# A change to a kernel

A Trainium2 kernel in raw Bass. Each change is traced through the code before it is run; then its result is given, and at the end why.

## The inputs

From the reference program:

~~~python
kernel_name = 'mk_adaln_d1_jaxref_r8_02bd31'
~~~

The reference program's inputs, by name, type and shape:

~~~text
L0_attn_x: float32 [8, 512, 128]
L0_attn_Wq: float32 [128, 128]
L0_attn_Wk: float32 [128, 128]
L0_attn_Wv: float32 [128, 256]
L0_attn_Wg: float32 [128, 256]
L0_attn_gk_w1: float32 [128, 16]
L0_attn_gk_w2: float32 [16, 128]
L0_attn_gk_b: float32 [128]
L0_attn_Wo: float32 [256, 128]
L0_attn_rms_w: float32 [64]
L0_ffn_router_w: float32 [8, 128]
L0_ffn_w1: float32 [8, 512, 128]
L0_ffn_w2: float32 [8, 128, 512]
L0_c: float32 [8, 128]
L0_wmod: float32 [128, 768]
~~~

## The kernel

This version passes the check below. Parts that the changes do not touch are left out, as marked.

~~~python
from contextlib import ExitStack
import numpy as np
import concourse.bass as bass
from concourse import mybir
F32 = mybir.dt.float32
F32R = mybir.dt.float32r
I32, U32 = mybir.dt.int32, mybir.dt.uint32
ALU = mybir.AluOpType
ACT = mybir.ActivationFunctionType
AX = mybir.AxisListType
P = 128
B, T, D = 8, 512, 128
H, HK, HV = 4, 32, 64
DK, DV = H * HK, H * HV
LR = 16
C = T // P
SUB = 32
NS = P // SUB
E, HID = 8, 512
KH = HID // P
# ... lines 21 to 25 left out
N = B * T
TOP = 2
BT = 256
BH = BT // P
REG = N + BT
SPARE = E * REG
# ... lines 32 to 38 stand in the diff
RW = D + 2
def build_program(nc, x, cT, wmod, wq, wk, wvg, gk_w1, gk_w2, gk_b, wo, rms_w, rwT, w1T, w2T, out):
    rows_dram = nc.dram_tensor("expert_rows", (ROWS, RW), F32, kind="Internal").ap()
    y_dram = nc.dram_tensor("expert_out", (TOP * N, D), F32, kind="Internal").ap()
    with ExitStack() as ctx:
        def sb(name, shape, dt=F32):
            return ctx.enter_context(nc.sbuf_tensor(name, shape, dt))
# ... lines 46 to 51 left out
        Id = sb("Id", [P, P])
        X = sb("X", [P, B, C, D])
        GBr = sb("GBr", [P, B, D])
        Count = sb("Count", [P, C + 1, E])
        PadP = sb("PadP", [P, 1])
# ... lines 57 to 66 stand in the diff
        Wvg = sa("Wvg", [P, 2 * DV])
        W1k, W2k = sa("W1k", [P, LR]), sa("W2k", [LR, DK])
        Gb = sa("Gb", [P, 1])
        Wo = sa("Wo", [P, 2, D])
# ... lines 71 to 74 left out
        Ones = sa("Ones", [P, P])
# ... lines 76 to 80 left out
        RegE = sa("RegE", [P, E])
        Jn = sa("Jn", [P, NBLK])
# ... lines 83 to 86 left out
        Rows = [sa(f"Rows{u}", [P, 4, D]) for u in range(2)]
        St6 = sa("St6", [P, 2, C, 6])
        Pad = sa("Pad", [P, 1])
        MV = sa("MV", [P, 2, C, 2])
        LnV, Rstd = sa("LnV", [P, 2, C]), sa("Rstd", [P, 2, C])
# ... lines 92 to 100 stand in the diff
        Decay = sa("Decay", [P, C])
        KT = sa("KT", [P, C, NS, P])
        KE = sa("KE", [P, C, P])
        QE = sa("QE", [P, T])
        WoR = QE[:, 0:2 * D].rearrange("p (j d) -> p j d", j=2)
        QB = sa("QB", [P, H, T])
        QS = sa("QS", [P, T])
        VG = sa("VG", [P, C, DV])
        Sg = [sa(f"Sg{u}", [P, C, DV]) for u in range(2)]
        KEt = sa("KEt", [P, 3, P])
        PT = [sa(f"PT{i}", [P, H, P]) for i in range(2)]
        S = [sa(f"S{c}", [P, DV]) for c in range(3)]
        Stmp = sa("Stmp", [P, 2, DV])
        Sgn = Stmp[:].rearrange("p a v -> p (a v)").rearrange("p (j d) -> p j d", j=4)
        O = sa("O", [P, C, DV])
# ... lines 116 to 122 stand in the diff
        Rk = sa("Rk", [P, 2, C, E, E])
        Sm = sa("Sm", [P, 4, C, E])
        Sel = sa("Sel", [P, C, E])
        Sel2 = sa("Sel2", [P, TOP, C, E])
        Pick = sa("Pick", [P, 2, TOP, C, E])
        Slot = sa("Slot", [P, TOP, C])
        SlotI = [sa(f"SlotI{u}", [P, TOP, C], U32) for u in range(2)]
# ... lines 130 to 149 stand in the diff
                 "ket sc_ps pt ds_ps s_tmp s_st o_ps o_sb sq ms lnms rms onrm ogat at_ps at_g x2 bn2 mv2 lnv2 rstd2 "
# ... lines 151 to 157 stand in the diff
            if isinstance(value, int) and value <= 0:
                return
            eng.wait_ge(s[name], value)
        block = ctx.enter_context(nc.Block())
        def last(b):
            return isinstance(b, int) and b == B - 1
        def output_gate(eng, ops, b, u):
            wait(eng, "o_sb", 2 * b + 2)
            wait(eng, "sq", b + 1)
            wait(eng, "vg", C * b + C)
# ... lines 168 to 174 stand in the diff
            ops.tensor_tensor(H2[:], H2[:], Rows[u][:, 2:3, :].to_broadcast([P, C, D]), ALU.mult).then_inc(s["h2"], 1)
            wait(eng, "h2", 2 * b + 1)
# ... lines 177 to 183 stand in the diff
            def turn(t, parity):
                for name, k in steps:
                    if not isinstance(t, int) or 0 <= t + k < B:
                        piece[name](t + k, (parity + k) % 2)
            first = max(behind + START, 2 - ahead)
            pairs = (B - 1 - ahead - first) // 2
            for t in range(-ahead, first):
                turn(t, t % 2)
# ... lines 192 to 199 stand in the diff
                    a(j + 2, (r + 2) % RING, turn + (r + 2) // RING)
# ... lines 201 to 215 stand in the diff
        def result(eng, ops, b, n, names):
            added, scaled, done = names
            eng.wait_ge(s[f"y_in{b}"], 16 * TOP)
            ops.tensor_tensor(Y[:, b, 0, :, :], Y[:, b, 0, :, :], Y[:, b, 1, :, :], ALU.add).then_inc(s[added], 1)
# ... lines 220 to 224 left out
        def _(sp):
# ... lines 226 to 238 left out
            sp.dma_start(W2[:], w2T.rearrange("p e (k d) -> p e k d", k=KH)).then_inc(s["w2_in"], 16)
            with sp.Fori(0, E - 1) as e:
                wait(sp, "w_lo", e + 1)
                sp.dma_start(Stage[:, 0, :], w1T[:, bass.ds(e + 1, 1), :].rearrange("p o n -> p (o n)")).then_inc(s["stage"], 16)
# ... lines 243 to 271 stand in the diff
            yv = y_dram.rearrange("(k b c p) d -> p b k c d", p=P, c=C, b=B)
            for b in range(B):
                for k in range(TOP):
                    sp.dma_start(Y[:, b, k, :, :], yv[:, b, k, :, :]).then_inc(s[f"y_in{b}"], 16)
# ... lines 276 to 284 left out
        def _(pool):
# ... lines 286 to 317 left out
                nc.gpsimd.tensor_tensor(PadP[:], Id[:, 0:1], Id[:, 0:1], ALU.mult).then_inc(s["held"], 1)
# ... lines 319 to 330 left out
                nc.gpsimd.tensor_tensor(W1[:, b, 1, :], Stage[:, 0, :], W1[:, b, 0, :].bitcast(F32), ALU.subtract).then_inc(s["w_lo"], 1)
            def gate_output(b, u):
                if not last(b):
                    output_gate(pool, nc.gpsimd, b, u)
            def project(b, u):
                if not last(b):
                    add_attention(pool, nc.gpsimd, b)
            def rows(b, u):
# ... lines 339 to 345 stand in the diff
                wait(pool, "w01", b + 1)
                carry_wait()
                for k in range(TOP):
                    for c in range(C):
# ... lines 350 to 369 stand in the diff
        @block.scalar
        def _(act):
            nc.scalar.preload_act_table_set("natural_log_exp_and_others")
# ... lines 373 to 388 left out
            def norm1(b, u):
                rstd(b, 0, "mv1", "lnv1", "rstd1")
            def norm2(b, u):
                rstd(b, 1, "mv2", "lnv2", "rstd2")
            def transpose(b, u):
                wait(act, "cols", 2)
                wait(act, "xT1", b + 1)
                nc.scalar.activation(HT[:], psT[:], ACT.Identity, scale=Cols[:, 1, bass.ds(b, 1)],
# ... lines 397 to 403 stand in the diff
                nc.scalar.mul(Q[:], pjB[:], float(HK ** -0.5)).then_inc(s["q_sb"], 1)
            def gates(b, u):
                wait(act, "gl_ps", b + 1)
                wait(act, "cum", b)
                nc.scalar.activation(GL[:], pjA[:], ACT.Identity, bias=Gb[:]).then_inc(s["gl_sb"], 1)
            def keys_copy(b, u):
# ... lines 410 to 468 left out
            def gb_rows(b, u):
                wait(act, "rows_fin", b + 1)
                nc.scalar.copy(GBr[:, b, :], Rows[u][:, 3, :]).then_inc(s["gb_row"], 1)
            def rms(b, u):
                wait(act, "ms", b + 1)
                nc.scalar.activation(Ms[:, 1, :], Ms[:, 0, :], ACT.Ln, scale=1.0 / HV, bias=EpsC[:]).then_inc(s["lnms"], 1)
                wait(act, "lnms", b + 1)
# ... lines 476 to 502 stand in the diff
                    wait(act, "h_ps", j * HB + (n + 1))
                    if n == 0:
                        wait(act, "y_ps", j - 1)
                    nc.scalar.activation(G[r % 2][:, k, :], psH[r % 2][n][:].rearrange("p (k t) -> p k t", k=KB),
                                         ACT.Gelu).then_inc(s["gelu"], 1)
# ... lines 508 to 515 stand in the diff
            dve.wait_ge(s["silu_act"], 3)
            v.scalar_tensor_tensor(SC[:, 3, :], CT[:], 0.0, SC[:, 2, :], ALU.min, ALU.subtract).then_inc(s["silu_dve"], 1)
            dve.wait_ge(s["silu_act"], 4)
            v.tensor_tensor(SilC[:], CT[:], SC[:, 3, :], ALU.mult).then_inc(s["silu_dve"], 1)
# ... lines 520 to 559 left out
                v.scalar_tensor_tensor(GL[:], GL[:], 0.0, Ln1[:], ALU.min, ALU.subtract).then_inc(s["g16"], 1)
# ... lines 561 to 599 left out
            def scores(b, u):
                wait(dve, "rows_ps", b)
                v.tensor_copy(SilB[:], SilC[:, bass.ds(b, 1)].to_broadcast([P, P])).then_inc(s["silu_b"], 1)
            def state(b, u):
# ... lines 604 to 609 stand in the diff
                for c in (1, 2):
                    wait(dve, "s_tmp", 2 * b + c)
                    wait(dve, "s_st", 3 * b + c)
                    v.scalar_tensor_tensor(S[c][:], S[c - 1][:], Decay[:, c:c + 1], Stmp[:, c - 1, :],
                                           ALU.mult, ALU.add).then_inc(s["s_st"], 1)
            def output(b, u):
# ... lines 616 to 630 left out
            def rms_norm(b, u):
# ... lines 632 to 634 left out
                wait(dve, "rms", b + 1)
                v.tensor_tensor(O[:].rearrange("p c (h v) -> p (c h) v", h=H), O[:].rearrange("p c (h v) -> p (c h) v", h=H),
                                Ms[:, 1, :].rearrange("p (n o) -> p n o", o=1).to_broadcast([P, C * H, HV]), ALU.mult).then_inc(s["onrm"], 1)
            def project(b, u):
# ... lines 639 to 645 stand in the diff
            def rows(b, u):
                wait(dve, f"scat{u}", (b - u) * (16 * TOP * C // 2))
                v.tensor_copy(HR[u][:, :, :, D:D + 1].rearrange("p k c o -> p k (c o)").bitcast(I32), Place[:, b, :, :]).then_inc(s["row_id"], 1)
            def logits(b, u):
# ... lines 650 to 652 left out
            def logits_copy(b, u):
# ... lines 654 to 661 left out
                v.tensor_reduce(R1[:, 0, :], LG[:], axis=AX.X, op=ALU.max).then_inc(s["route"], 1)
# ... lines 663 to 665 left out
                v.tensor_tensor(rk[1], rk[1], bf, ALU.mult).then_inc(s["route"], 1)
# ... lines 667 to 670 left out
                v.tensor_tensor(rk[0], rk[0], rk[1], ALU.add).then_inc(s["route"], 1)
# ... lines 672 to 690 left out
                v.tensor_reduce(R1[:, 1, :], Sm[:, 1, :, :], axis=AX.X, op=ALU.add).then_inc(s["route"], 1)
# ... lines 692 to 702 left out
                v.tensor_tensor(pick[0], sel2, flat(Sm[:, 3, :, :]), ALU.mult).then_inc(s["route"], 1)
# ... lines 704 to 707 left out
            def slots(b, u):
# ... lines 709 to 713 left out
                v.tensor_tensor(Sm[:, 0, :, :], psT[:, 2 * C * E:3 * C * E].rearrange("p (c e) -> p c e", c=C),
                                RegE[:].rearrange("p (o e) -> p o e", o=1).to_broadcast([P, C, E]), ALU.add).then_inc(s["slot"], 1)
                wait(dve, "slot", b + 1)
                v.tensor_tensor(pick[1], sel2, flat(Sm[:, 0, :, :]), ALU.mult).then_inc(s["route"], 1)
                wait(dve, "route", 9 * b + 8)
# ... lines 719 to 761 stand in the diff
                                    min_val=0, max_val=E - 1)
                v.tensor_copy(W1b[r % 2][:], W1[:, bass.ds(at, 1), :, :].rearrange("p o a n -> p (o a) n")).then_inc(s["w1_b"], 1)
                wait(dve, "xt_ps", j + 1)
# ... lines 765 to 778 stand in the diff
        @block.tensor
        def _(pe):
            mm = nc.tensor.matmul
            pe.wait_ge(s["wmod_in"], 16)
            pe.wait_ge(s["silu_dve"], 2)
            for j in range(2):
                ins = mm(psT[:, j * B:(j + 1) * B], Wmod[:, j * D:(j + 1) * D], SilC[:], start=True, stop=True)
# ... lines 786 to 788 left out
            def transpose(b, u):
                wait(pe, "xhat1", C * b + C)
                wait(pe, "rows", b)
                for c in range(C):
                    ins = nc.tensor.transpose(psT[:, c * P:(c + 1) * P], Xh[:, c, :], Id[:])
                ins.then_inc(s["xT1"], 1)
            def query(b, u):
                pe.wait_ge(s["proj_in"], 96)
                wait(pe, "hT", b + 1)
                wait(pe, "vg", C * b)
                mm(pjA[0:LR, :], W1k[:], HT[:], start=True, stop=True).then_inc(s["uT_ps"], 1)
            def query_q(b, u):
# ... lines 801 to 807 stand in the diff
            def values(b, u, c):
                if c == 0:
# ... lines 810 to 841 left out
            def scores(b, u):
                wait(pe, "ktil", (NS + 1) * b + NS + 1)
                wait(pe, "s_tmp", 2 * b)
                for c in range(3):
                    ins = nc.tensor.transpose(psK[:, c * P:(c + 1) * P], KE[:, c, :], Id[:])
                ins.then_inc(s["ket_ps"], 1)
# ... lines 848 to 853 stand in the diff
                wait(pe, "vg", C * b + C)
                for c in range(3):
                    ds = psD[:, c * DV:(c + 1) * DV] if c < 2 else psK[:, 0:DV]
                    ins = mm(ds, KEt[:, c, :], VG[:, c, 0:DV], start=True, stop=True)
                ins.then_inc(s["ds_ps"], 1)
# ... lines 859 to 865 stand in the diff
            def project(b, u):
                wait(pe, "wo_fin", 1)
                wait(pe, "oT", 2 * b + 2)
                wait(pe, "o_sb", 2 * b + 2)
                for c in range(C):
                    for j in range(2):
                        ins = mm(psO[:, c * P:(c + 1) * P], OT[:, j, c * P:(c + 1) * P], Wo[:, j, :],
                                 start=(j == 0), stop=(j == 1))
                ins.then_inc(s["at_ps"], 1)
            def logits(b, u):
# ... lines 876 to 879 left out
                for c in range(C):
                    ins = nc.tensor.transpose(psT[:, c * P:(c + 1) * P], H2[:, c, :], Id[:])
                ins.then_inc(s["xT2"], 1)
            def logits_mm(b, u):
                wait(pe, "h2T", b + 1)
                wait(pe, "attn_in", 64)
                for c in range(C):
                    ins = mm(psT[:, c * E:(c + 1) * E], H2T[:, c * P:(c + 1) * P], Rw[:], start=True, stop=True)
                ins.then_inc(s["lg_ps"], 1)
# ... lines 889 to 923 stand in the diff
                wait(pe, "w1_b", j + 1)
                wait(pe, "gelu", (j - 1) * HB)
                for n in range(HB):
                    for i in range(KB):
                        k = n * KB + i
                        o = psH[r % 2][n][:, i * BT:(i + 1) * BT]
                        w1 = [W1b[r % 2][:, part, k * P:(k + 1) * P] for part in range(2)]
                        mm(o, w1[0], XThi[r % 2][:], start=True, stop=False)
                        mm(o, w1[0], XTlo[r % 2][:], start=False, stop=False)
                        ins = mm(o, w1[1], XThi[r % 2][:], start=False, stop=True)
# ... lines 934 to 948 stand in the diff
    from concourse.bass_utils import run_bass_kernel_spmd
# ... lines 950 to 976 left out
~~~

## The check

Each version is built for the chip and then run in the instruction-level simulator with its race detector on. The run must end, and the outputs must be finite and agree with the reference within bounds. A version can fail by a data race, a semaphore race, a deadlock, NaN or inf, wrong values, a read of memory that it has not written, or a refusal by the build. The simulator fills memory that was never written with NaN and refuses most reads of bytes that still belong to an earlier tile. The race detector takes semaphore waits and drains, with what follows from them, as order. Queue order serves between TensorE's matmuls and transposes, except in the row-tile case below; on another engine it does not order a compute instruction's write after an earlier compute instruction's read, whatever the distance. It also counts as data races, when nothing orders them, two engines on one PSUM bank and 32-partition quadrant, reads included; two matmuls from different row tiles of one tiling mode into one bank and quadrant; and two Pool instructions in which different Q7 cores both read or both write the same 16 partitions, the cores being counted from each operand's start partition. A wait on an engine's compute instruction covers its earlier compute instructions. Most reads of SBUF or PSUM bytes last written under another tensor's name are refused, padding included.

## Change 1, to the kernel above

~~~diff
--- before.py
+++ after.py
@@ -32,7 +32,11 @@
 ROWS = SPARE + BT
 RING = 4
 NBLK = (TOP * N + E * (BT - 1)) // BT
-TURNS = (NBLK - 2) // RING
+EARLY = B - 2
+EB = 16
+LATE = NBLK - EB
+assert EB % RING == 0 and EB * BT <= TOP * T * EARLY - E * (BT - 1) + BT - 1
+TURNS = (LATE - 2) // RING
 POOL_OUT = (1, 5)
 DVE_OUT = tuple(b for b in range(B) if b not in POOL_OUT)
 START = 1
@@ -57,10 +61,17 @@
         PadRow = sb("PadRow", [P, BH, RW])
         Tab = sb("Tab", [P, 2, NBLK], I32)
         PadAt = sb("PadAt", [P, E], I32)
+        XR = [sb(f"XR{r}", [P, BH, RW]) for r in range(RING)]
+        Ids = [sb(f"Ids{r}", [P, BH, 2], U32) for r in range(RING)]
+        W1b = [sb(f"W1b{u}", [P, 2, HID], F32R) for u in range(2)]
+        XThi = [sb(f"XThi{u}", [P, BT], F32R) for u in range(2)]
+        XTlo = [sb(f"XTlo{u}", [P, BT], F32R) for u in range(2)]
+        G = [sb(f"G{u}", [P, KH, BT]) for u in range(2)]
+        YS = [sb(f"YS{r}", [P, BH, D]) for r in range(RING)]
         a_ctx = ExitStack()
         def sa(name, shape, dt=F32):
             return a_ctx.enter_context(nc.sbuf_tensor(name, shape, dt))
-        Stage = sa("Stage", [P, 2, HID])
+        Stage = sa("Stage", [P, 1, HID])
         Wmod = sa("Wmod", [P, MODS * D])
         CT = sa("CT", [P, B])
         Wq, Wk = sa("Wq", [P, DK]), sa("Wk", [P, DK])
@@ -92,9 +103,9 @@
         Xh = sa("Xh", [P, C, D])
         HT = sa("HT", [P, T])
         H2T = sa("H2T", [P, T])
-        UT = sa("UT", [LR, T])
         Q, K = sa("Q", [P, T]), sa("K", [P, C, P])
         GL, Ln1 = sa("GL", [P, T]), sa("Ln1", [P, T])
+        UT = Ln1[0:LR, :]
         Cum = sa("Cum", [P, C, NS, SUB])
         ExpQ = sa("ExpQ", [P, 2, T])
         ExpB = sa("ExpB", [P, T])
@@ -116,7 +127,7 @@
         Ms = sa("Ms", [P, 2, C * H])
         OT = sa("OT", [P, 2, T])
         Sq = OT[:].rearrange("p j t -> p (j t)").rearrange("p (c v) -> p c v", c=C)
-        At = sa("At", [P, C, D])
+        At = Stmp[:].rearrange("p a v -> p (a v)").rearrange("p (c d) -> p c d", c=C)
         H2 = sa("H2", [P, C, D])
         HR = [sa(f"HR{u}", [P, TOP, C, RW]) for u in range(2)]
         LG = sa("LG", [P, C, E])
@@ -130,20 +141,18 @@
         R1 = sa("R1", [P, 4, C])
         Nb = sa("Nb", [P, 4, E])
         NbI = sa("NbI", [P, 2, E], I32)
-        Le = Stage[:].rearrange("p a n -> p (a n)")[:, 0:2 * NBLK * E].rearrange("p (a j e) -> p a j e", a=2, e=E)
-        Bl = sa("Bl", [P, 4, NBLK])
+        Le = Stage[:].rearrange("p a n -> p (a n)")[:, 0:2 * LATE * E].rearrange("p (a j e) -> p a j e", a=2, e=E)
+        Bl = sa("Bl", [P, 4, LATE])
+        NbE = sa("NbE", [P, 6, E])
+        LeE = Stage[:].rearrange("p a n -> p (a n)")[:, 0:2 * EB * E].rearrange("p (a j e) -> p a j e", a=2, e=E)
+        BlE = sa("BlE", [P, 4, EB])
         a_ctx.close()
-        XR = [sb(f"XR{r}", [P, BH, RW]) for r in range(RING)]
-        Ids = [sb(f"Ids{r}", [P, BH, 2], U32) for r in range(RING)]
-        W1b = [sb(f"W1b{u}", [P, 2, HID], F32R) for u in range(2)]
-        XThi = [sb(f"XThi{u}", [P, BT], F32R) for u in range(2)]
-        XTlo = [sb(f"XTlo{u}", [P, BT], F32R) for u in range(2)]
-        G = [sb(f"G{u}", [P, KH, BT]) for u in range(2)]
-        YS = [sb(f"YS{r}", [P, BH, D]) for r in range(RING)]
         Y = sb("Y", [P, B, TOP, C, D])
         psA = [bank(f"ps{i}") for i in range(8)]
         psT, pjA, pjB, psS0, psS1, psK, psD, psO = psA
-        psX, psH, psY = (psA[0], psA[7]), (psA[1:3], psA[3:5]), psA[5:7]
+        psX, psY = psS1[:, 0:BT], psS1[:, BT:2 * BT]
+        psH = ((pjA, pjB), (psK, psD))
+        CNT = 3 * C * E
         names = ("c_in wmod_in proj_in attn_in ident_a ident const silu_b cols_ps cols rows_ps rows rows_used rows_mul "
                  "rows_fin wo_fin bn1 mv1 lnv1 rstd1 xhat1 xT1 hT uT_ps uT q_ps q_sb gl_ps gl_sb k_ps k_sb vg_ps abs1 "
                  "ex1 ln1 g16 cum difk difq expk expq expb ktil qe hmask qblk qs ket_ps "
@@ -151,7 +160,7 @@
                  "xhat2 h2 xT2 h2T lg_ps lg row_h row_id rk4 sh ex sel sel2 carry count pos_ps slot w01 slotu scat0 scat1 "
                  "stage w2_in w_hi w_lo cnt_ps tab_row tab_e pad_at padrow pads table gb_row decay xt_ps xt_hi xt_lo h_ps "
                  "gelu w1_b y_ps ys0 ys1 ysum ygb yfin ysum_p ygb_p yfin_p out_dma silu_act silu_dve rk01 rows_ab oT_ps held "
-                 "xin0 xin1 route ids xblk0 xblk1 xblk2 xblk3 ysc0 ysc1 ysc2 ysc3 xin2 vg oT ").split()
+                 "cnt_e cnt_sb xin0 xin1 route ids xblk0 xblk1 xblk2 xblk3 ysc0 ysc1 ysc2 ysc3 xin2 vg oT ").split()
         names += [f"y_in{b}" for b in range(B)]
         s = {n: sem(n) for n in names}
         def wait(eng, name, value):
@@ -168,7 +177,7 @@
             ops.tensor_tensor(O[:], O[:], Sg[u][:], ALU.mult).then_inc(s["ogat"], 1)
         def add_attention(eng, ops, b):
             wait(eng, "at_g", b + 1)
-            ops.tensor_tensor(X[:, b, :, :], X[:, b, :, :], At[:], ALU.add).then_inc(s["x2"], 1)
+            ops.tensor_tensor(X[:, b, :, :], X[:, b, :, :], At, ALU.add).then_inc(s["x2"], 1)
         def modulate(eng, ops, b, u):
             wait(eng, "xhat2", b * C + C)
             wait(eng, "rows_fin", b + 1)
@@ -177,7 +186,7 @@
             ops.tensor_tensor(H2[:], H2[:], Rows[u][:, 1:2, :].to_broadcast([P, C, D]), ALU.add).then_inc(s["h2"], 1)
         def part(piece, which):
             return lambda b, u: piece(b, u, which)
-        def pipeline(eng, order, **piece):
+        def pipeline(eng, order, drain, blocks, **piece):
             steps = [(word[:-2], int(word[-2:])) for word in order.split()]
             assert sorted(n for n, k in steps) == sorted(piece)
             ahead, behind = max(k for n, k in steps), -min(k for n, k in steps)
@@ -192,8 +201,17 @@
             with eng.Fori(0, pairs) as i:
                 for j in range(2):
                     turn(i * 2 + (first + j), (first + j) % 2)
-            for t in range(first + 2 * pairs, B + behind):
+            for t in range(first + 2 * pairs, B - 1):
                 turn(t, t % 2)
+            rest = [(name, b) for name, k in steps for b in range(B - 1 + k, B)]
+            done = [word.split(":") for word in drain.split() if ":" in word]
+            assert sorted(rest) == sorted((name, int(b)) for name, b in done)
+            for word in drain.split():
+                if ":" in word:
+                    name, b = word.split(":")
+                    piece[name](int(b), int(b) % 2)
+                else:
+                    blocks(word)
         def block_pipeline(a, b, c):
             def step(j, r, turn, rest):
                 if rest >= 2:
@@ -201,15 +219,21 @@
                 if rest >= 1:
                     b(j + 1, (r + 1) % RING, turn + (r + 1) // RING)
                 c(j, r, turn)
-            a(0, 0, 0)
-            a(1, 1, 0)
-            b(0, 0, 0)
-            return step
+            def early(word):
+                if word == "fill":
+                    a(0, 0, 0)
+                    a(1, 1, 0)
+                    b(0, 0, 0)
+                    return
+                first, _, end = word.partition("-")
+                for j in range(int(first), int(end or first) + 1):
+                    step(j, j % RING, j // RING, 2)
+            return step, early
         def run_blocks(eng, step):
             with eng.Fori(0, TURNS) as i:
                 for r in range(RING):
-                    step(i * RING + r, r, i, 2)
-            for j in range(TURNS * RING, NBLK):
+                    step(i * RING + (EB + r), r, i + EB // RING, 2)
+            for j in range(EB + TURNS * RING, NBLK):
                 step(j, j % RING, j // RING, NBLK - 1 - j)
         def nothing(j, r, turn):
             pass
@@ -243,29 +267,31 @@
             sp.wait_ge(s["padrow"], 2)
             pad = PadRow[:]
             sp.dma_start(rows_dram[SPARE:SPARE + BT, :].rearrange("(j p) d -> p j d", p=P), pad).then_inc(s["pads"], 16)
+            def first_row(j):
+                return sp.value_load(Tab[0:1, 0, j:j + 1] if isinstance(j, int) else Tab[0:1, 0, bass.ds(j, 1)], min_val=0, max_val=SPARE)
+            def load(at, r):
+                sp.dma_start(XR[r][:], rows_dram[bass.ds(at, BT), :].rearrange("(j p) d -> p j d", p=P)).then_inc(s[f"xblk{r}"], 16)
+            def next_load(j, r):
+                wait(sp, "xt_ps", j + (1 - RING))
+                wait(sp, "ids", j + (1 - RING))
+                load(first_row(j), r)
+            for u in range(2):
+                sp.wait_ge(s[f"scat{u}"], 16 * TOP * C * EARLY // 2)
+            sp.wait_ge(s["tab_row"], 1)
+            for j in range(EB):
+                next_load(j, j % RING)
             sp.wait_ge(s["pad_at"], 1)
             for e in range(E):
                 at = sp.value_load(PadAt[0:1, e:e + 1], min_val=e * REG, max_val=e * REG + N)
                 sp.dma_start(rows_dram[bass.ds(at, BT), :].rearrange("(j p) d -> p j d", p=P), pad).then_inc(s["pads"], 16)
-            def first_row(j):
-                return sp.value_load(Tab[0:1, 0, j:j + 1] if isinstance(j, int) else Tab[0:1, 0, bass.ds(j, 1)], min_val=0, max_val=SPARE)
-            def load(at, r):
-                sp.dma_start(XR[r][:], rows_dram[bass.ds(at, BT), :].rearrange("(j p) d -> p j d", p=P)).then_inc(s[f"xblk{r}"], 16)
-            sp.wait_ge(s["tab_row"], 1)
-            rows = [first_row(r) for r in range(RING)]
             sp.wait_ge(s["pads"], 16 * (E + 1))
             for u in range(2):
                 sp.wait_ge(s[f"scat{u}"], 16 * TOP * C * B // 2)
-            for r in range(RING):
-                load(rows[r], r)
-            def next_load(j, r):
-                wait(sp, "xt_ps", j + (1 - RING))
-                wait(sp, "ids", j + (1 - RING))
-                load(first_row(j), r)
-            with sp.Fori(0, NBLK // RING - 1) as i:
+            sp.wait_ge(s["tab_row"], 2)
+            with sp.Fori(0, LATE // RING) as i:
                 for r in range(RING):
-                    next_load(i * RING + (RING + r), r)
-            for j in range(NBLK // RING * RING, NBLK):
+                    next_load(i * RING + (EB + r), r)
+            for j in range(EB + LATE // RING * RING, NBLK):
                 next_load(j, j % RING)
             for r in range(RING):
                 sp.wait_ge(s[f"ysc{r}"], 16 * BH * len(range(r, NBLK, RING)))
@@ -339,7 +365,7 @@
                 if not last(b):
                     modulate(pool, nc.gpsimd, b, u)
             def scatter(b, u):
-                wait(pool, "held", b)
+                wait(pool, "held", b if not last(b) and not (isinstance(b, int) and b == EARLY) else b + 1 if b == EARLY else b + 5)
                 wait(pool, "slotu", b + 1)
                 wait(pool, "row_h", TOP * b + TOP)
                 wait(pool, "row_id", b + 1)
@@ -350,20 +376,22 @@
                         nc.gpsimd.indirect_dma_start(
                             rows_dram, bass.IndirectOffsetOnAxis(ap=SlotI[u][:, k, c:c + 1], axis=0), HR[u][:, k, c, :], None,
                             bounds_check=ROWS - 1, oob_is_err=False).then_inc(s[f"scat{u}"], 16)
-            pipeline(pool, (
-                "p1_keys+1 p1_starts+1 p2_project+0 p3_scatter-1 p3_rows+0 p2_weights+1 "
-                "p2_outgate+1"),
-                     p1_keys=keys, p1_starts=queries_start, p2_weights=low_parts, p2_outgate=gate_output,
-                     p2_project=project, p3_rows=rows, p3_scatter=scatter)
             def c(j, r, turn):
-                wait(pool, "held", j + B)
+                wait(pool, "held", j + B if not isinstance(j, int) or j >= 5 else j + B - 1 if j else B - 2)
                 wait(pool, f"ys{r % 2}", turn * (BH * RING // 2) + (r // 2 + 1) * BH)
                 carry_wait()
                 for half in range(BH):
                     nc.gpsimd.indirect_dma_start(
                         y_dram, bass.IndirectOffsetOnAxis(ap=Ids[r][:, half, 0:1], axis=0), YS[r][:, half, :], None,
                         bounds_check=TOP * N - 1, oob_is_err=False).then_inc(s[f"ysc{r}"], 16)
-            run_blocks(pool, block_pipeline(nothing, nothing, c))
+            step, early = block_pipeline(nothing, nothing, c)
+            pipeline(pool, (
+                "p1_keys+1 p1_starts+1 p2_project+0 p3_scatter-1 p3_rows+0 p2_weights+1 "
+                "p2_outgate+1"),
+                     "p2_project:7 0 p3_scatter:6 p3_rows:7 1-4 p3_scatter:7 5-15", early,
+                     p1_keys=keys, p1_starts=queries_start, p2_weights=low_parts, p2_outgate=gate_output,
+                     p2_project=project, p3_rows=rows, p3_scatter=scatter)
+            run_blocks(pool, step)
             pool.wait_ge(s["gb_row"], B)
             for n, b in enumerate(POOL_OUT):
                 result(pool, nc.gpsimd, b, n, ("ysum_p", "ygb_p", "yfin_p"))
@@ -397,7 +425,8 @@
                                      bias=Cols[:, 0, bass.ds(b, 1)]).then_inc(s["hT"], 1)
             def query(b, u):
                 wait(act, "uT_ps", b + 1)
-                nc.scalar.copy(UT[:], pjA[0:LR, :]).then_inc(s["uT"], 1)
+                wait(act, "g16", b)
+                nc.scalar.copy(UT, pjA[0:LR, :]).then_inc(s["uT"], 1)
             def query_copy(b, u):
                 wait(act, "q_ps", b + 1)
                 wait(act, "qs", b)
@@ -476,27 +505,13 @@
                 nc.scalar.activation(Ms[:, 1, :], Ms[:, 1, :], ACT.Exp, scale=-0.5).then_inc(s["rms"], 1)
             def output_transpose(b, u, j):
                 wait(act, "oT_ps", 2 * b + j + 1)
-                nc.scalar.copy(OT[:, j, :], (psS0, psS1)[j][:]).then_inc(s["oT"], 1)
+                nc.scalar.copy(OT[:, j, :], (psS0, psO if last(b) else psS1)[j][:]).then_inc(s["oT"], 1)
             def logits(b, u):
                 wait(act, "xT2", b + 1)
                 nc.scalar.copy(H2T[:], psT[:]).then_inc(s["h2T"], 1)
             def rank(b, u):
                 wait(act, "sh", b + 1)
                 nc.scalar.activation(Sm[:, 1, :, :], Sm[:, 0, :, :], ACT.Exp).then_inc(s["ex"], 1)
-            pipeline(act, (
-                "p2_keysT+0 p1_norm+1 p2_rows+0 p2_weights+0 p1_transpose+1 "
-                "p2_output01+0 p1_rank+1 p1_query+1 p3_norm-1 p1_gates+1 p1_keycopy+1 p1_loggates+1 "
-                "p2_output23+0 p2_squares+0 p1_values01+1 p3_logits-1 p2_gbrow+0 p1_values23+1 p2_rms+0 "
-                "p1_differences+1 p1_decays+1 p2_transpose0+0 p2_transpose1+0 p1_starts+1 p3_rank-1 "
-                "p1_keys+1"),
-                     p1_norm=norm1, p1_transpose=transpose, p1_rank=query, p1_query=query_copy, p1_gates=gates,
-                     p1_keycopy=keys_copy, p1_loggates=log_gates, p1_values01=part(values, range(0, 2)),
-                     p1_values23=part(values, range(2, 4)), p1_differences=differences, p1_decays=decays,
-                     p1_starts=decays_start, p1_keys=keys,
-                     p2_keysT=scores, p2_rows=modulation, p2_weights=state, p2_output01=part(output, 0),
-                     p2_output23=part(output, 1), p2_squares=squares, p2_gbrow=gb_rows, p2_rms=rms,
-                     p2_transpose0=part(output_transpose, 0), p2_transpose1=part(output_transpose, 1),
-                     p3_norm=norm2, p3_logits=logits, p3_rank=rank)
             def b(j, r, turn):
                 for n in range(HB):
                     k = slice(n * KB, (n + 1) * KB)
@@ -508,8 +523,31 @@
             def a(j, r, turn):
                 wait(act, "xt_ps", j + 1)
                 wait(act, "h_ps", j * HB - HB)
-                nc.scalar.copy(XThi[r % 2][:], psX[r % 2][:, 0:BT]).then_inc(s["xt_hi"], 1)
-            run_blocks(act, block_pipeline(a, b, nothing))
+                nc.scalar.copy(XThi[r % 2][:], psX).then_inc(s["xt_hi"], 1)
+            step, early_blocks = block_pipeline(a, b, nothing)
+            def early(word):
+                if word in ("exp", "gelu"):
+                    nc.scalar.preload_act_table_set({"exp": "natural_log_exp_and_others", "gelu": "gelu_and_others"}[word])
+                else:
+                    early_blocks(word)
+            pipeline(act, (
+                "p2_keysT+0 p1_norm+1 p2_rows+0 p2_weights+0 p1_transpose+1 "
+                "p2_output01+0 p1_rank+1 p1_query+1 p3_norm-1 p1_gates+1 p1_keycopy+1 p1_loggates+1 "
+                "p2_output23+0 p2_squares+0 p1_values01+1 p3_logits-1 p2_gbrow+0 p1_values23+1 p2_rms+0 "
+                "p1_differences+1 p1_decays+1 p2_transpose0+0 p2_transpose1+0 p1_starts+1 p3_rank-1 "
+                "p1_keys+1"),
+                     "p2_keysT:7 p2_rows:7 p2_weights:7 p2_output01:7 p3_norm:6 p2_output23:7 p2_squares:7 p3_logits:6 "
+                     "p2_gbrow:7 p2_rms:7 p3_rank:6 gelu fill p2_transpose0:7 p2_transpose1:7 0 1 exp p3_norm:7 gelu 2 "
+                     "p3_logits:7 3 exp p3_rank:7 gelu 4-15", early,
+                     p1_norm=norm1, p1_transpose=transpose, p1_rank=query, p1_query=query_copy, p1_gates=gates,
+                     p1_keycopy=keys_copy, p1_loggates=log_gates, p1_values01=part(values, range(0, 2)),
+                     p1_values23=part(values, range(2, 4)), p1_differences=differences, p1_decays=decays,
+                     p1_starts=decays_start, p1_keys=keys,
+                     p2_keysT=scores, p2_rows=modulation, p2_weights=state, p2_output01=part(output, 0),
+                     p2_output23=part(output, 1), p2_squares=squares, p2_gbrow=gb_rows, p2_rms=rms,
+                     p2_transpose0=part(output_transpose, 0), p2_transpose1=part(output_transpose, 1),
+                     p3_norm=norm2, p3_logits=logits, p3_rank=rank)
+            run_blocks(act, step)
         @block.vector
         def _(dve):
             v = nc.vector
@@ -604,6 +642,7 @@
                 wait(dve, "ds_ps", b + 1)
                 v.tensor_tensor(S[0][:], psD[:, 0:DV], hm, ALU.mult).then_inc(s["s_st"], 1)
                 wait(dve, "rows_used", b)
+                wait(dve, "x2", b)
                 for c in (1, 2):
                     v.tensor_tensor(Stmp[:, c - 1, :], psD[:, DV:2 * DV] if c == 1 else psK[:, 0:DV], hm,
                                     ALU.mult).then_inc(s["s_tmp"], 1)
@@ -639,7 +678,7 @@
                 wait(dve, "at_ps", b + 1)
                 wait(dve, "x2", b)
                 wait(dve, "rows_used", b + 1)
-                v.tensor_tensor(At[:], psO[:].rearrange("p (c d) -> p c d", c=C), Rows[u][:, 0:1, :].to_broadcast([P, C, D]),
+                v.tensor_tensor(At, psO[:].rearrange("p (c d) -> p c d", c=C), Rows[u][:, 0:1, :].to_broadcast([P, C, D]),
                                 ALU.mult).then_inc(s["at_g"], 1)
                 if last(b):
                     add_attention(dve, v, b)
@@ -719,43 +758,62 @@
                 v.tensor_reduce(Slot[:].rearrange("p k c -> p (k c)"), pickr[1], axis=AX.X, op=ALU.add).then_inc(s["route"], 1)
                 wait(dve, "route", 9 * b + 9)
                 v.tensor_copy(SlotI[u][:], Slot[:]).then_inc(s["slotu"], 1)
-            pipeline(dve, (
-                "p1_stats+1 p2_mask0+0 p1_norm+1 p2_mask1+0 p2_state+0 p3_stats-1 p2_rows+0 p2_rowgates+0 "
-                "p3_norm-1 p2_mask2+0 p3_places-1 p2_mask3+0 p1_loggates+1 p1_sums+1 p3_rows-1 "
-                "p1_differences+1 p2_squares+0 p1_diffq+1 p2_rms+0 p3_logits-1 p1_keys01+1 p1_keys23+1 "
-                "p3_rank-1 p1_keysend+1 p3_counts-1 p2_project+0 p3_softmax-1 p3_slots-1 p2_silu+1"),
-                     p1_stats=stats1, p1_norm=norm1, p1_loggates=values, p1_sums=sums, p1_differences=differences,
-                     p1_diffq=differences_q, p1_keys01=part(keys, range(0, 2)), p1_keys23=part(keys, range(2, 4)),
-                     p1_keysend=keys_end, p2_silu=scores, p2_mask0=part(masked, 0),
-                     p2_mask1=part(masked, 1), p2_state=state, p2_rows=output, p2_rowgates=row_gates,
-                     p2_mask2=part(masked, 2), p2_mask3=part(masked, 3),
-                     p2_squares=rms, p2_rms=rms_norm, p2_project=project, p3_stats=stats2, p3_norm=norm2,
-                     p3_places=rows, p3_rows=logits, p3_logits=logits_copy, p3_rank=rank, p3_counts=counts,
-                     p3_softmax=softmax, p3_slots=slots)
+                if isinstance(b, int) and b == EARLY - 1:
+                    wait(dve, "cnt_e", 1)
+                    v.tensor_copy(NbE[:, 0, :], psT[:, CNT:CNT + E]).then_inc(s["cnt_sb"], 1)
+                    wait(dve, "cnt_sb", 1)
             chain = [0]
             def link(ins):
                 chain[0] += 1
                 ins.then_inc(s["table"], 1)
                 dve.wait_ge(s["table"], chain[0])
-            dve.wait_ge(s["cnt_ps"], 1)
-            dve.wait_ge(s["w_lo"], E)
-            link(v.tensor_copy(Nb[:, 0, :], psT[:, 0:E]))
-            v.tensor_tensor(PadAt[:], Nb[:, 0, :], RegE[:], ALU.add).then_inc(s["pad_at"], 1)
-            link(v.tensor_scalar(NbI[:, 0, :], Nb[:, 0, :], float(BT - 1), None, ALU.add))
-            link(v.tensor_scalar(NbI[:, 1, :], NbI[:, 0, :], BT.bit_length() - 1, None, ALU.logical_shift_right))
-            link(v.tensor_copy(Nb[:, 1, :], NbI[:, 1, :]))
-            link(v.tensor_tensor_scan(Nb[:, 2, :], Ones[:, 0:E], Nb[:, 1, :], 0.0, ALU.mult, ALU.add))
-            ends = Nb[:, 2, :].rearrange("p (o e) -> p o e", o=1).to_broadcast([P, NBLK, E])
-            jn = Jn[:].rearrange("p (j o) -> p j o", o=1).to_broadcast([P, NBLK, E])
-            link(v.tensor_tensor(Le[:, 0, :, :], ends, jn, ALU.is_le))
-            link(v.tensor_reduce(Bl[:, 0, :], Le[:, 0, :, :], axis=AX.X, op=ALU.add))
-            v.tensor_scalar(Tab[:, 1, :], Bl[:, 0, :], float(E - 1), None, ALU.min).then_inc(s["tab_e"], 1)
-            link(v.tensor_tensor(Le[:, 1, :, :], Le[:, 0, :, :], Nb[:, 1, :].rearrange("p (o e) -> p o e", o=1).to_broadcast([P, NBLK, E]), ALU.mult))
-            link(v.tensor_reduce(Bl[:, 1, :], Le[:, 1, :, :], axis=AX.X, op=ALU.add))
-            link(v.tensor_tensor(Bl[:, 2, :], Jn[:], Bl[:, 1, :], ALU.subtract))
-            link(v.tensor_scalar(Bl[:, 3, :], Bl[:, 0, :], float(REG), None, ALU.mult))
-            link(v.scalar_tensor_tensor(Bl[:, 0, :], Bl[:, 2, :], float(BT), Bl[:, 3, :], ALU.mult, ALU.add))
-            v.tensor_scalar(Tab[:, 0, :], Bl[:, 0, :], float(SPARE), None, ALU.min).then_inc(s["tab_row"], 1)
+            def early_table():
+                dve.wait_ge(s["w_lo"], E)
+                f, ends = NbE[:, 1, :], NbE[:, 2, :]
+                link(v.tensor_copy(NbI[:, 0, :], NbE[:, 0, :]))
+                link(v.tensor_scalar(NbI[:, 1, :], NbI[:, 0, :], BT.bit_length() - 1, None, ALU.logical_shift_right))
+                link(v.tensor_copy(f, NbI[:, 1, :]))
+                link(v.tensor_tensor_scan(ends, Ones[:, 0:E], f, 0.0, ALU.mult, ALU.add))
+                over = lambda a: a.rearrange("p (o e) -> p o e", o=1).to_broadcast([P, EB, E])
+                jn = Jn[:, 0:EB].rearrange("p (j o) -> p j o", o=1).to_broadcast([P, EB, E])
+                link(v.tensor_tensor(LeE[:, 0, :, :], over(ends), jn, ALU.is_le))
+                link(v.tensor_reduce(BlE[:, 0, :], LeE[:, 0, :, :], axis=AX.X, op=ALU.add))
+                v.tensor_copy(Tab[:, 1, 0:EB], BlE[:, 0, :]).then_inc(s["tab_e"], 1)
+                link(v.tensor_tensor(LeE[:, 1, :, :], LeE[:, 0, :, :], over(f), ALU.mult))
+                link(v.tensor_reduce(BlE[:, 1, :], LeE[:, 1, :, :], axis=AX.X, op=ALU.add))
+                link(v.tensor_tensor(BlE[:, 2, :], Jn[:, 0:EB], BlE[:, 1, :], ALU.subtract))
+                link(v.tensor_scalar(BlE[:, 3, :], BlE[:, 0, :], float(REG), None, ALU.mult))
+                v.scalar_tensor_tensor(Tab[:, 0, 0:EB], BlE[:, 2, :], float(BT), BlE[:, 3, :], ALU.mult, ALU.add).then_inc(s["tab_row"], 1)
+                dve.wait_ge(s["tab_e"], 1)
+            def late_table():
+                took, before, ahead = NbE[:, 3, :], NbE[:, 4, :], NbE[:, 5, :]
+                link(v.tensor_scalar(took, NbE[:, 2, :], float(EB), None, ALU.min))
+                link(v.tensor_tensor(before, NbE[:, 2, :], NbE[:, 1, :], ALU.subtract))
+                link(v.tensor_scalar(before, before, float(EB), None, ALU.min))
+                link(v.tensor_tensor(took, took, before, ALU.subtract))
+                dve.wait_ge(s["cnt_ps"], 1)
+                link(v.tensor_copy(Nb[:, 0, :], psT[:, CNT:CNT + E]))
+                v.tensor_tensor(PadAt[:], Nb[:, 0, :], RegE[:], ALU.add).then_inc(s["pad_at"], 1)
+                link(v.tensor_scalar(NbI[:, 0, :], Nb[:, 0, :], float(BT - 1), None, ALU.add))
+                link(v.tensor_scalar(NbI[:, 1, :], NbI[:, 0, :], BT.bit_length() - 1, None, ALU.logical_shift_right))
+                link(v.tensor_copy(Nb[:, 1, :], NbI[:, 1, :]))
+                link(v.tensor_copy(ahead, Nb[:, 1, :]))
+                link(v.tensor_tensor(ahead[:, 0:E - 1], Nb[:, 1, 0:E - 1], took[:, 1:E], ALU.subtract))
+                link(v.tensor_tensor(Nb[:, 2, :], Nb[:, 1, :], took, ALU.subtract))
+                link(v.tensor_tensor_scan(Nb[:, 3, :], Ones[:, 0:E], Nb[:, 2, :], 0.0, ALU.mult, ALU.add))
+                over = lambda a: a.rearrange("p (o e) -> p o e", o=1).to_broadcast([P, LATE, E])
+                jn = Jn[:, 0:LATE].rearrange("p (j o) -> p j o", o=1).to_broadcast([P, LATE, E])
+                link(v.tensor_tensor(Le[:, 0, :, :], over(Nb[:, 3, :]), jn, ALU.is_le))
+                link(v.tensor_reduce(Bl[:, 0, :], Le[:, 0, :, :], axis=AX.X, op=ALU.add))
+                v.tensor_scalar(Tab[:, 1, EB:], Bl[:, 0, :], float(E - 1), None, ALU.min).then_inc(s["tab_e"], 1)
+                link(v.tensor_tensor(Le[:, 1, :, :], Le[:, 0, :, :], over(ahead), ALU.mult))
+                link(v.tensor_reduce(Bl[:, 1, :], Le[:, 1, :, :], axis=AX.X, op=ALU.add))
+                link(v.tensor_tensor(Bl[:, 2, :], Jn[:, 0:LATE], Bl[:, 1, :], ALU.subtract))
+                link(v.tensor_scalar(Bl[:, 2, :], Bl[:, 2, :], took[:, 0:1], float(BT), ALU.add, ALU.mult))
+                link(v.tensor_scalar(Bl[:, 3, :], Bl[:, 0, :], float(REG), None, ALU.mult))
+                link(v.tensor_tensor(Bl[:, 1, :], Bl[:, 2, :], Bl[:, 3, :], ALU.add))
+                v.tensor_scalar(Tab[:, 0, EB:], Bl[:, 1, :], float(SPARE), None, ALU.min).then_inc(s["tab_row"], 1)
+                dve.wait_ge(s["tab_e"], 2)
             def a(j, r, turn):
                 wait(dve, "h_ps", j * HB - HB)
                 at = dve.value_load(Tab[0:1, 1, j:j + 1] if isinstance(j, int) else Tab[0:1, 1, bass.ds(j, 1)],
@@ -765,14 +823,39 @@
                 wait(dve, f"ysc{r}", turn * (16 * BH))
                 v.tensor_copy(Ids[r][:], XR[r][:, :, D:RW].bitcast(U32)).then_inc(s["ids"], 1)
                 wait(dve, "xt_hi", j + 1)
-                v.tensor_tensor(XTlo[r % 2][:], psX[r % 2][:, 0:BT], XThi[r % 2][:].bitcast(F32), ALU.subtract).then_inc(s["xt_lo"], 1)
+                v.tensor_tensor(XTlo[r % 2][:], psX, XThi[r % 2][:].bitcast(F32), ALU.subtract).then_inc(s["xt_lo"], 1)
             def c(j, r, turn):
                 wait(dve, "y_ps", j + 1)
-                y = psY[r % 2][:, 0:BT].rearrange("p (h d) -> p h d", h=BH)
+                y = psY.rearrange("p (h d) -> p h d", h=BH)
                 for half in range(BH):
                     v.tensor_scalar(YS[r][:, half, :], y[:, half, :], Ids[r][:, half, 1:2].bitcast(F32), None,
                                     ALU.mult).then_inc(s[f"ys{r % 2}"], 1)
-            run_blocks(dve, block_pipeline(a, nothing, c))
+            step, early_blocks = block_pipeline(a, nothing, c)
+            def early(word):
+                if word == "table":
+                    early_table()
+                elif word == "table2":
+                    late_table()
+                else:
+                    early_blocks(word)
+            pipeline(dve, (
+                "p1_stats+1 p2_mask0+0 p1_norm+1 p2_mask1+0 p2_state+0 p3_stats-1 p2_rows+0 p2_rowgates+0 "
+                "p3_norm-1 p2_mask2+0 p3_places-1 p2_mask3+0 p1_loggates+1 p1_sums+1 p3_rows-1 "
+                "p1_differences+1 p2_squares+0 p1_diffq+1 p2_rms+0 p3_logits-1 p1_keys01+1 p1_keys23+1 "
+                "p3_rank-1 p1_keysend+1 p3_counts-1 p2_project+0 p3_softmax-1 p3_slots-1 p2_silu+1"),
+                     "p2_mask0:7 p2_mask1:7 p2_state:7 p3_stats:6 p2_rows:7 p2_rowgates:7 p3_norm:6 p2_mask2:7 p3_places:6 "
+                     "p2_mask3:7 table p3_rows:6 p2_squares:7 p3_logits:6 p3_rank:6 p3_counts:6 p2_rms:7 fill 0 p2_project:7 "
+                     "p3_stats:7 p3_softmax:6 p3_slots:6 1 p3_norm:7 2 p3_places:7 p3_rows:7 3 p3_logits:7 p3_rank:7 "
+                     "p3_counts:7 4 p3_softmax:7 p3_slots:7 table2 5-15", early,
+                     p1_stats=stats1, p1_norm=norm1, p1_loggates=values, p1_sums=sums, p1_differences=differences,
+                     p1_diffq=differences_q, p1_keys01=part(keys, range(0, 2)), p1_keys23=part(keys, range(2, 4)),
+                     p1_keysend=keys_end, p2_silu=scores, p2_mask0=part(masked, 0),
+                     p2_mask1=part(masked, 1), p2_state=state, p2_rows=output, p2_rowgates=row_gates,
+                     p2_mask2=part(masked, 2), p2_mask3=part(masked, 3),
+                     p2_squares=rms, p2_rms=rms_norm, p2_project=project, p3_stats=stats2, p3_norm=norm2,
+                     p3_places=rows, p3_rows=logits, p3_logits=logits_copy, p3_rank=rank, p3_counts=counts,
+                     p3_softmax=softmax, p3_slots=slots)
+            run_blocks(dve, step)
             dve.wait_ge(s["gb_row"], B)
             for n, b in enumerate(DVE_OUT):
                 result(dve, v, b, n, ("ysum", "ygb", "yfin"))
@@ -801,7 +884,7 @@
                 mm(pjB[:], Wq[:], HT[:], start=True, stop=True).then_inc(s["q_ps"], 1)
             def gates(b, u):
                 wait(pe, "uT", b + 1)
-                mm(pjA[:], W2k[:], UT[:], start=True, stop=True).then_inc(s["gl_ps"], 1)
+                mm(pjA[:], W2k[:], UT, start=True, stop=True).then_inc(s["gl_ps"], 1)
             def gates_k(b, u):
                 wait(pe, "q_sb", b + 1)
                 mm(pjB[:], Wk[:], HT[:], start=True, stop=True).then_inc(s["k_ps"], 1)
@@ -848,6 +931,8 @@
             def modulation(b, u):
                 wait(pe, "silu_b", b + 1)
                 wait(pe, "slot", b - 1)
+                if isinstance(b, int) and b == EARLY + 1:
+                    wait(pe, "cnt_sb", 1)
                 mm(psT[:], SilB[:], Wmod[:, 2 * D:6 * D], start=True, stop=True).then_inc(s["rows_ps"], 1)
             def state(b, u):
                 wait(pe, "ket", b + 1)
@@ -859,7 +944,7 @@
             def output_transpose(b, u):
                 wait(pe, "onrm", b + 1)
                 wait(pe, "pt", C * b + C)
-                for j, ps in enumerate((psS0, psS1)):
+                for j, ps in enumerate((psS0, psO if last(b) else psS1)):
                     for c in range(C):
                         ins = nc.tensor.transpose(ps[:, c * P:(c + 1) * P], O[:, c, j * P:(j + 1) * P], Id[:])
                     ins.then_inc(s["oT_ps"], 1)
@@ -889,35 +974,19 @@
             def rank(b, u):
                 wait(pe, "lg", b + 1)
                 wait(pe, "count", b * C + C)
+                if isinstance(b, int) and b in (EARLY - 1, B - 1):
+                    mm(psT[:, CNT:CNT + E], Ones[:], Count[:, C, :], start=True, stop=True).then_inc(s["cnt_e" if b < B - 1 else "cnt_ps"], 1)
                 pos = psT[:, 2 * C * E:3 * C * E]
                 mm(pos, Earlier[:], Sel[:].rearrange("p c e -> p (c e)"), start=True, stop=False)
                 mm(pos, Ones[:], Count[:, 0:C, :].rearrange("p c e -> p (c e)"), start=False, stop=True).then_inc(s["pos_ps"], 1)
-            pipeline(pe, (
-                "p1_transpose+1 p2_chunk1+0 p1_rank+1 p1_query+1 p1_gates+1 p1_keys+1 p2_score2+0 "
-                "p2_score3+0 p2_chunk2+0 p2_chunk3+0 p3_transpose-1 p1_values0+1 p1_values1+1 "
-                "p1_values2+1 p1_values3+1 p3_logits-1 p2_transpose+0 p2_project+0 p2_keysT+1 p3_rank-1 "
-                "p2_score0+1 p2_score1+1 p2_rows+1 p2_state+1 p2_chunk0+1"),
-                     p1_transpose=transpose, p1_rank=query, p1_query=query_q, p1_gates=gates, p1_keys=gates_k,
-                     p1_values0=part(values, 0), p1_values1=part(values, 1), p1_values2=part(values, 2),
-                     p1_values3=part(values, 3), p2_keysT=scores, p2_score0=part(score, 0), p2_score1=part(score, 1),
-                     p2_rows=modulation, p2_state=state, p2_chunk0=part(chunk, 0), p2_chunk1=part(chunk, 1),
-                     p2_score2=part(score, 2), p2_score3=part(score, 3), p2_chunk2=part(chunk, 2),
-                     p2_chunk3=part(chunk, 3), p2_transpose=output_transpose, p2_project=project,
-                     p3_transpose=logits, p3_logits=logits_mm, p3_rank=rank)
-            pe.wait_ge(s["slot"], B)
-            mm(psT[:, 0:E], Ones[:], Count[:, C, :], start=True, stop=True).then_inc(s["cnt_ps"], 1)
-            pe.wait_ge(s["tab_e"], 1)
-            pe.wait_ge(s["w_lo"], E)
-            pe.wait_ge(s["w2_in"], 16)
-            pe.wait_ge(s["at_g"], B)
             def expert(j):
                 at = Tab[0:1, 1, j:j + 1] if isinstance(j, int) else Tab[0:1, 1, bass.ds(j, 1)]
                 return pe.value_load(at, min_val=0, max_val=E - 1)
             def a(j, r, turn):
                 wait(pe, f"xblk{r}", turn * 16 + 16)
-                wait(pe, "xt_lo", j - 1)
+                wait(pe, "xt_lo", j)
                 for half in range(BH):
-                    ins = nc.tensor.transpose(psX[r % 2][:, half * P:(half + 1) * P], XR[r][:, half, 0:D], Id[:])
+                    ins = nc.tensor.transpose(psX[:, half * P:(half + 1) * P], XR[r][:, half, 0:D], Id[:])
                 ins.then_inc(s["xt_ps"], 1)
             def b(j, r, turn):
                 wait(pe, "xt_lo", j + 1)
@@ -934,15 +1003,40 @@
                     ins.then_inc(s["h_ps"], 1)
             def c(j, r, turn):
                 e = expert(j)
-                wait(pe, f"ys{r % 2}", turn * (BH * RING // 2) + r // 2 * BH)
+                wait(pe, f"ys{(r + 1) % 2}", turn * (BH * RING // 2) + (r + 1) // 2 * BH)
                 wait(pe, "gelu", j * HB + HB)
                 for half in range(BH):
                     t = slice(half * P, (half + 1) * P)
                     for k in range(KH):
                         w2 = W2[:, bass.ds(e, 1), k, :].rearrange("p o d -> p (o d)")
-                        ins = mm(psY[r % 2][:, half * D:(half + 1) * D], G[r % 2][:, k, t], w2, start=(k == 0), stop=(k == KH - 1))
+                        ins = mm(psY[:, half * D:(half + 1) * D], G[r % 2][:, k, t], w2, start=(k == 0), stop=(k == KH - 1))
                 ins.then_inc(s["y_ps"], 1)
-            run_blocks(pe, block_pipeline(a, b, c))
+            step, early_blocks = block_pipeline(a, b, c)
+            def early(word):
+                if word == "fill":
+                    pe.wait_ge(s["tab_e"], 1)
+                    pe.wait_ge(s["w_lo"], E)
+                    pe.wait_ge(s["w2_in"], 16)
+                    pe.wait_ge(s["pt"], C * B)
+                    pe.wait_ge(s["vg"], C * B)
+                    pe.wait_ge(s["s_st"], 3 * B)
+                early_blocks(word)
+            pipeline(pe, (
+                "p1_transpose+1 p2_chunk1+0 p1_rank+1 p1_query+1 p1_gates+1 p1_keys+1 p2_score2+0 "
+                "p2_score3+0 p2_chunk2+0 p2_chunk3+0 p3_transpose-1 p1_values0+1 p1_values1+1 "
+                "p1_values2+1 p1_values3+1 p3_logits-1 p2_transpose+0 p2_project+0 p2_keysT+1 p3_rank-1 "
+                "p2_score0+1 p2_score1+1 p2_rows+1 p2_state+1 p2_chunk0+1"),
+                     "p2_chunk1:7 p2_score2:7 p2_score3:7 p2_chunk2:7 p2_chunk3:7 p3_transpose:6 p3_logits:6 fill "
+                     "p2_transpose:7 0 p2_project:7 p3_rank:6 1 2 p3_transpose:7 3 p3_logits:7 p3_rank:7 4-15", early,
+                     p1_transpose=transpose, p1_rank=query, p1_query=query_q, p1_gates=gates, p1_keys=gates_k,
+                     p1_values0=part(values, 0), p1_values1=part(values, 1), p1_values2=part(values, 2),
+                     p1_values3=part(values, 3), p2_keysT=scores, p2_score0=part(score, 0), p2_score1=part(score, 1),
+                     p2_rows=modulation, p2_state=state, p2_chunk0=part(chunk, 0), p2_chunk1=part(chunk, 1),
+                     p2_score2=part(score, 2), p2_score3=part(score, 3), p2_chunk2=part(chunk, 2),
+                     p2_chunk3=part(chunk, 3), p2_transpose=output_transpose, p2_project=project,
+                     p3_transpose=logits, p3_logits=logits_mm, p3_rank=rank)
+            pe.wait_ge(s["tab_e"], 2)
+            run_blocks(pe, step)
 _INS = ["x", "cT", "wmod", "wq", "wk", "wvg", "gk_w1", "gk_w2", "gk_b", "wo", "rms_w", "rwT", "w1T", "w2T"]
 def kernel(**inputs):
     import concourse.bacc as bacc
~~~

### Trace

1. Hunks in order.
- Constants: EARLY=6, EB=16, NBLK=(8192+2040)//256=39, LATE=23, TURNS=5.
- XR, Ids, W1b, XThi, XTlo, G, YS move before `a_ctx`; Stage halves.
- `UT = Ln1[0:LR, :]`; At becomes a view of Stmp.
- Le, Bl resized; NbE, LeE, BlE new.
- `psX, psY` are the two halves of psS1; psH is ((pjA,pjB),(psK,psD)); CNT=96.
- New semaphores cnt_e, cnt_sb.
- `pipeline` gains a drain list; `block_pipeline` gains `early`; `run_blocks` starts at EB.
- SP: 16 early loads, then pads, then late loads.
- Pool: new `held` values; blocks interleaved.
- ACT: `g16` wait, psO for b=7, table preloads.
- DVE: `x2` wait, count copy at b=5, two tables, single psX/psY.
- PE: `cnt_sb` wait, count matmul inside `rank`, `xt_lo` and `ys` waits changed, waits at `fill`.

2. Build asserts. 16·256=4096 ≤ 6144−2040+255=4359 holds. Pool's `rest` is project:7, scatter:6, scatter:7, rows:7, as in its drain. PE's is chunk1, score2, score3, chunk2, chunk3, transpose, project at 7 and three p3 pieces at 6 and 7, all listed. Le takes 2·23·8=368 and LeE 256 of Stage's 512 floats. If `Stage[:, 1, :]` is still used, it is in lines left out.

3. Are the special batches Python ints? ahead=1; START=1, so first=max(behind+1,1)=2 for behind=1. pairs=(8−1−1−2)//2=2, so the Fori covers t=2..5 and t=6 is static. p3 pieces at t=6 have b=5, an int, so `b == EARLY - 1` fires on PE and DVE. `p2_rows+1` at t=6 gives b=7=EARLY+1. scatter:6 sits in the drain. All four conditions are reached.

4. Space. The moved tiles take per partition: XR 4·1040=4160, Ids 64 before padding, W1b 8192, XThi 4096/2=2048, XTlo 2048, G 8192, YS 4096, in total 28800 B. Freed: Stage 2048, UT 2048, At 2048, plus a little from Bl. Growth in the attention phase is about 22.7 KB. Y, 32768 B, now lies on top of these tiles over the freed `a_ctx` space. W1, W2 and several other declarations are left out, so the total cannot be formed.

5. UT inside Ln1. ACT's write waits `g16 ≥ b`, which covers DVE's read of Ln1 for b−1. PE reads UT after `uT`. ACT's `gates` waits `gl_ps` before p1_loggates, so the Ln1 rewrite follows PE's read. The tensor name is the same.

6. At inside Stmp. `state` waits `x2 ≥ b` before writing Stmp, covering the add of b−1. `project` waits `rows_used ≥ b+1` for the Sgn view. The Stmp reads carry `s_st`; `at_ps` follows `o_sb` 2b+2, from chunks that consume S. The chunk lines are left out.

7. `held` values. Pool issues scatters 0..5, c0, scatter 6, c1..c4, scatter 7, c5 onward. With one increment per `carry_wait`, the counts on entry are: c0 6 (B−2), scatter 6 7 (b+1), c1 8 (j+B−1) to c4 11, scatter 7 12 (b+5), c5 13 (j+B). Every value matches.

8. Count matmul. It writes psT[96:104] before `pos` at 64:96; `pos` reopens with start=True and keeps those bytes. DVE `slots(5)` reads after `pos_ps`, then `cnt_e`, and waits `cnt_sb`. PE's next psT write is `modulation(7)`, whose `slot ≥ 6` alone would precede the count copy; `wait(pe, "cnt_sb", 1)` closes that gap. For b=7 PE's psT writes end with `pos`, which DVE waits on in slots:7 before table2.

9. psX and psY share bank psS1: can two engines meet on it? Per the Trainium skill, "PSUM — Partial Sum Buffer", different columns of one bank and quadrant still collide, reads included. PE order: a0, a1, b0, then per step a(j+2), b(j+1), c(j).
- PE a(j) writes psX after `xt_lo ≥ j`, DVE's read for j−1.
- ACT a(j) reads psX after `xt_ps ≥ j+1`.
- DVE a(j) reads psX after `xt_hi ≥ j+1`.
- PE c(j) writes psY after ys of block j−1 and `gelu`; DVE c(j) reads after `y_ps ≥ j+1`.

10. PE a(j+3) against DVE c(j). PE a3 waits `xt_lo ≥ 3`, DVE a2. DVE order is a2, c0, a3, c1. DVE c0 reads psY after a2, and PE a3 waits only `xblk3` and `xt_lo`. In PE order c0 precedes a3, so both DVE c0 and PE a3 become ready once `y_ps ≥ 1` and a2 is done. Between c0 and a3 on PE stand project:7 and rank:6. `rank(6)` waits `lg ≥ 7` and `count ≥ 28`, from DVE p3_logits:6 and p3_counts:6, which precede DVE's `fill 0`. project:7 waits `oT` 16 from ACT, whose transposes follow only its `fill`, with a1 waiting `xt_ps` 2. None of these follows DVE c0. So PE's transposes into psS1[0:256] for block 3 are unordered against DVE's `tensor_scalar` reads of psS1[256:512] for block 0.

11. A middle trip, with no interleaved piece: PE runs c5 then a8. a8 waits `xt_lo ≥ 8`, DVE a7, which precedes DVE c5. `xblk0` for block 8 follows `xt_ps` and `ids ≥ 5`, which are earlier still. The `ys` wait for block 5 stands in PE c6, after a8. The conflict recurs on each such step.

12. PE c(j) against the psX readers. PE c0 follows b1, which waits `xt_lo ≥ 2`, covering a1 only. ACT a2 precedes its gelu for b1, but c0 waits `gelu ≥ HB`, block 0's. ACT a2 and DVE a2 read psX while PE c0 writes psY, with no wait between: ACT runs a2 after b0 and both transposes, and PE c0 waits on neither `xt_hi` 3 nor `xt_lo` 3. This pair comes earlier than the one in step 10, and is a second conflict on psS1.

13. The new `ys` wait. For r=0: ys1 ≥ turn·4, block j−1 of the previous turn. For r=1: ys0 ≥ turn·4+2, block r=0. For r=3: ys0 ≥ turn·4+4. It guards psY's bytes correctly but not psX.

14. A wait cycle before that point? PE `fill` waits `tab_e` 1 from DVE `table`, which needs mask3:7 and `w_lo`, both earlier. `xblk0` needs scat ≥ 16·8·3=384 per parity (batches 0..5) and `tab_row` 1. Scatter 6 comes after Pool's c0, so the count cannot include it. PE a1 waits DVE a0, which follows p2_rms:7, fed by ACT p2_rms:7 before ACT's `fill`. transpose:7 waits `onrm` 8, also earlier. PE a2 waits DVE a1, and PE c0 waits ACT b0. No cycle precedes block 0's c.

15. Weighing. The build asserts hold, and the SBUF total is open only through unprinted declarations, so a refusal for space cannot be shown. The aliases and `held` counts close. The shared bank psS1 leaves PE writes unordered against ACT and DVE reads on every schedule, first at PE c0 against the reads for block 2. The forecast is a data race by PSUM bank conflict.

Verdict before the run: it fails with a data race (chance of passing: 4 in 100).

### Result

The version failed with a data race.

~~~text
PsumBankConflict: PSUM bank conflict (core 0): Activation READ(ps4) and the earlier PE WRITE(ps4) both use PSUM bank 4, partitions 0-31, and nothing orders them: the earlier instruction is PE instruction #657 and engine Activation is only synchronized with PE instructions through #641.
Prior Instruction I-5129 :  PE Matmult out=[dt.float32@ps4_set+256:[[512, 128], [1, 128]]] in=[dt.float32@W2_set:R[PE_tmp_5127][[4096, 128], [1, 128]], dt.float32@G0_set+768:[[1024, 128], [1, 128]]] start_tensor_calc=False stop_tensor_calc=True tile_size=(128, 128) tile_position=(0, 0) 
Current Instruction I-2013 : ACT TensorCopy wait:S[h_ps]>=2 out=[dt.float32r@XThi0_set:[[256, 128], [1, 256]]] in=[dt.float32@ps4_set:[[512, 128], [1, 256]]]  update:S[xt_hi]++1
~~~

## Trying a fix

Step 12 found this pair: PE #657 is a block-0 product from `G0` and `W2` into `ps4` columns 256 up, Activation's `XThi0` copy is block 2's, and its `h_ps` ≥ 2 reaches only #641. `psX` and `psY` need separate banks, with `psS0`'s last transpose copied out before block 0's product.

~~~diff
--- before.py
+++ after.py
@@ -151,5 +151,5 @@
         psA = [bank(f"ps{i}") for i in range(8)]
         psT, pjA, pjB, psS0, psS1, psK, psD, psO = psA
-        psX, psY = psS1[:, 0:BT], psS1[:, BT:2 * BT]
+        psX, psY = psS1[:, 0:BT], psS0[:, 0:BT]
         psH = ((pjA, pjB), (psK, psD))
         CNT = 3 * C * E
@@ -1004,4 +1004,6 @@
             def c(j, r, turn):
                 e = expert(j)
+                if isinstance(j, int) and j == 0:
+                    pe.wait_ge(s["oT"], 2 * B - 1)
                 wait(pe, f"ys{(r + 1) % 2}", turn * (BH * RING // 2) + (r + 1) // 2 * BH)
                 wait(pe, "gelu", j * HB + HB)
~~~

`psX` stays in `psS1` and is guarded by `xt_lo`; `psY` moves to `psS0` and is guarded by `ys`. That also removes step 10's pair. `oT` ≥ 15 covers ACT's copy out of `psS0` for batch 7, and `pt` covers the masked scores. ACT makes that copy after its `fill` and before its step 0, so no wait cycle appears. A left-out user of `psS0`, or a fault hidden later in the drain or the late table, remains the risk. Chance of passing: 70 in 100.

The patched version passed the check.

The pass confirms separate banks for `psX` and `psY` with the `oT` wait: a cure, though not run on a chip. Block 0's product now waits for batch 7's first copy out of `psS0`. The run did not test that wait alone. In the cause, "its `h_ps` ≥ 2 reaches only #641" is false: `xt_ps` ≥ 3 reaches #641, block 2's last transpose, and `h_ps` ≥ 2 ends earlier, at block 0. That `pt` and `oT` together cover every earlier use of `psS0` rests on left-out lines; the pass agrees with it.

## Why change 1 failed

The rule is in the message and agrees with the Trainium skill, "PSUM — Partial Sum Buffer": two engines on one bank and quadrant collide even at disjoint columns. The kernel before the change was protected by separate banks, `(psA[0], psA[7])` for `psX` and `psA[5:7]` for `psY`.

On a chip (not run), an overlap in time raises `PSUM_COLLISION` and the reader mostly gets wrong data.

The trace in hindsight. Step 12 decided it and holds: it names the pair of the message.

The second conflict, of steps 10 and 11, follows from the code but was not reported; the patched version lacks it, since `psY` has its own bank there.

The first run reached the simulator, which settles the build doubts of steps 2 and 4. Steps 5, 6 and 7 rested on left-out lines: the `Ln1` writer, the chunk and `rows_used` lines, and one `held` increment per `carry_wait`. The pass of the patched version, which keeps those lines, agrees with them but does not test step 7's counts one by one.

To carry over. When a change packs two PSUM buffers into column ranges of one bank, check every access of either buffer by one engine against every access of the other buffer by another engine, reads against reads included, for a chain of waits. Waits that guard each buffer's own bytes do not guard the bank and quadrant.
